# A change to a kernel

A Trainium2 kernel in raw Bass. Each change is traced through the code before it is run; then its result is given, and at the end why.

## The inputs

From the reference program:

~~~python
kernel_name = 'mk_gnn_preln_d2_gnn_r8_997d68'
~~~

The reference program's inputs, by name, type and shape:

~~~text
x: float32 [6250, 128]
src: int32 [100000]
dst: int32 [100000]
edge_attr_128: float32 [100000, 128]
L0_gnn_W1: float32 [2, 128, 128]
L0_gnn_b1: float32 [2, 128]
L0_gnn_gamma: float32 [2, 128]
L0_gnn_beta: float32 [2, 128]
L0_gnn_W2: float32 [2, 128, 128]
L0_gnn_b2: float32 [2, 128]
L1_gnn_w1a: float32 [128, 128]
L1_gnn_b1a: float32 [128]
L1_gnn_w1b: float32 [128, 128]
L1_gnn_b1b: float32 [128]
L1_gnn_eps1: float32 []
L1_gnn_w2a: float32 [128, 128]
L1_gnn_b2a: float32 [128]
L1_gnn_w2b: float32 [128, 128]
L1_gnn_b2b: float32 [128]
L1_gnn_eps2: float32 []
~~~

## The kernel

This version passes the check below. Parts that the changes do not touch are left out, as marked.

~~~python
from contextlib import ExitStack
from itertools import accumulate, groupby
from math import sqrt
import concourse.bass as bass
from concourse import mybir
ALU = mybir.AluOpType
ACT = mybir.ActivationFunctionType
AX_X = mybir.AxisListType.X
F32 = mybir.dt.float32
I32 = mybir.dt.int32
I16 = mybir.dt.int16
F16 = mybir.dt.float16
BF16 = mybir.dt.bfloat16
U8 = mybir.dt.uint8
P = 128
NODES = 6250
EDGES = 100000
D = 128
ROW_BYTES = 4 * D
# ... lines 20 to 30 left out
BLOCKS = -(-NODES // P)
PADDED = BLOCKS * P
ACC = PADDED + WIN
GB = 4
GROUPS = -(-BLOCKS // GB)
# ... lines 36 to 66 left out
UNIT_OF = [k for k, n in enumerate(UNIT_SIZES) for _ in range(n)]
# ... lines 68 to 96 left out
    layer, k = divmod(n, TURNS)
# ... lines 98 to 100 left out
def slot_chunks(n, u):
    chunks = turn_chunks(n)
    return [c for i, c in enumerate(chunks) if 1 + i * (SLOTS - 1) // len(chunks) == u]
# ... lines 104 to 138 left out
LAYERS = 4
# ... lines 140 to 142 left out
assert CB % 2 == 0 and CB - IOTA <= IOTA <= 1024 and MOST_CHUNKS <= CELL_RING and EPP * D == 512
assert CBANKS == 4 and UPG * CW <= 512 and HALF_B * UPG >= CELL_RING * BLOCKS // 2
def group_blocks(g):
    return range(g * GB, min((g + 1) * GB, BLOCKS))
def group_cols(g):
    return g * GB * P, len(group_blocks(g)) * P
# ... lines 149 to 151 left out
def gnn_kernel(nc, x, src, dst, edge_attr, W1, b1, gamma, beta, W2, b2,
               w1a, b1a, w1b, b1b, eps1, w2a, b2a, w2b, b2b, eps2, out):
    with ExitStack() as ctx:
        ctx.enter_context(nc.allow_non_contiguous_dma(reason="columns of biases"))
        def sb(name, shape, dt=F32):
            return ctx.enter_context(nc.sbuf_tensor(name, shape, dt))
        def sem(name):
            return ctx.enter_context(nc.semaphore(name))
        count_store = nc.dram_tensor("count_store", [KEPT, P, CB], F16, kind="Internal").ap()
        table = nc.dram_tensor("node_table", [PADDED, D], F32, kind="Internal").ap()
        ident = sb("ident", [P, P])
        iota_c = sb("iota_c", [P, IOTA], I16)
        round_off = sb("round_off", [P, BLOCKS + 1])
        ones_row = sb("ones_row", [1, P])
        half_rows = sb("half_rows", [1, 2, P])
        w_first = sb("w_first", [P, LAYERS, D])
        w_second = sb("w_second", [P, LAYERS, D])
        bias_first = sb("bias_first", [P, LAYERS])
        bias_second = sb("bias_second", [P, LAYERS])
# ... lines 171 to 176 stand in the diff
        hid = sb("hid", [P, PADDED])
        raw = hid[:, 0:4 * SUP].bitcast(I32).rearrange("p (t e) -> p t e", t=4)
        flt = hid[:, 4 * SUP:8 * SUP].rearrange("p (t e) -> p t e", t=4)
        src_c = hid[:, 8 * SUP:8 * SUP + CHUNKS].bitcast(I32).rearrange("p (s j) -> p s j", j=EPP)
        src_hi = hid[:, 8 * SUP + CHUNKS:8 * SUP + 2 * CHUNKS].bitcast(I32).rearrange("p (s j) -> p s j", j=EPP)
        edge_cell = hid[:, 8 * SUP:8 * SUP + CHUNKS]
        RAW0 = 8 * SUP + 3 * CHUNKS + SUPERS
        raw_stats = hid[:, RAW0:RAW0 + 6 * RAW_CHUNKS].rearrange("p (c k) -> p c k", k=6)
        raw_tmp = hid[:, RAW0 + 6 * RAW_CHUNKS:RAW0 + 9 * RAW_CHUNKS].rearrange("p (k c) -> p k c", k=3)
        raw_neg_mean = hid[:, RAW0 + 9 * RAW_CHUNKS:RAW0 + 10 * RAW_CHUNKS]
        raw_var = hid[:, RAW0 + 10 * RAW_CHUNKS:RAW0 + 11 * RAW_CHUNKS]
        raw_rstd = hid[:, RAW0 + 11 * RAW_CHUNKS:RAW0 + 12 * RAW_CHUNKS]
# ... lines 189 to 192 left out
        base_f = hid[0:1, 8 * SUP + 3 * CHUNKS:8 * SUP + 3 * CHUNKS + SUPERS]
        pair_f = sb("pair_f", [1, PAIRED])
        spare = hid[0:1, 0:4 * SUP]
# ... lines 196 to 209 left out
        rows_x = sb("rows_x", [P, BLOCKS, D])
        rows_h = sb("rows_h", [P, BLOCKS, D])
        acc = sb("acc", [P, ACC])
        hid_rows = hid[:, :].rearrange("p (b d) -> p b d", d=D)
# ... lines 214 to 224 left out
        xg = sb("xg", [P, XG, SLOTS, EPP, D])
        raw_idx = sb("raw_idx", [P, RAW_TURNS, SLOTS, EPP], I32)
        first_i = sb("first_i", [1, 2, WINDOWS], I32)
        hot = hid[:, 0:2 * SLOTS * EPP * WIN].rearrange("p (q u j w) -> p q u j w", q=2, u=SLOTS, j=EPP)
        late_hot = rows_h[:, :, :].rearrange("p b d -> p (b d)")[:, 0:2 * SLOTS * EPP * WIN].rearrange(
# ... lines 230 to 233 left out
        counts = [cell_room[:, 0:UPG * HALF_B * CW].rearrange("p (s c) -> p s c", s=UPG),
                  hid[:, :].bitcast(F16)[:, 0:UPG * (BLOCKS - HALF_B) * CW].rearrange("p (s c) -> p s c", s=UPG)]
        row_slot = sb("row_slot", [P, EPP * D])
        row_slots = [row_slot[:, :], hid[:, PADDED - EPP * D:PADDED]]
        product = row_slot[:, 0:UPG * CW].rearrange("p (s c) -> p s c", s=UPG)
        count_out = sb("count_out", [P, 2, CB], F16)
        xp_room = sb("xp_room", [P, BLOCKS * PARTS * D], BF16)
        xp = xp_room[:, :].rearrange("p (b q d) -> p b q d", q=PARTS, d=D)
        w_rows = xp_room[:, 0:8 * D].bitcast(F32).rearrange("p (k d) -> p k d", d=D)
        src_hot = xp_room[:, 8 * D:(8 + 2 * MOST_HOTS) * D].bitcast(F16).rearrange("p (h j d) -> p h j d", h=2, d=D)
        LN0 = (8 + 2 * MOST_HOTS) * D
        ln_stats = xp_room[:, LN0:LN0 + 12 * BLOCKS].bitcast(F32).rearrange("p (b k) -> p b k", k=6)
        RING0 = LN0 + 5 * D
        ea = xp_room[:, RING0:RING0 + 2 * RING * SLOTS * EPP * D].bitcast(F32).rearrange(
            "p (t u j d) -> p t u j d", t=RING, u=SLOTS, j=EPP)
        psG = ctx.enter_context(nc.psum_tensor("psG", [P, 4, 512], F32))
        psA = ctx.enter_context(nc.psum_tensor("psA", [P, 4, 512], F32))
        iota_bank = psG[:, 2, :].bitcast(I16)
        ea_stage = psG[:, 3, 0:EPP * D]
        params_loaded = sem("params_loaded")
# ... lines 254 to 286 left out
        bias_added = sem("bias_added")
        rows_ready = sem("rows_ready")
        table_written = sem("table_written")
        cols_turned = sem("cols_turned")
        cols_ready = sem("cols_ready")
        first_done = sem("first_done")
        hid_ready = sem("hid_ready")
        bn_var_ready = sem("bn_var_ready")
        bn_std_ready = sem("bn_std_ready")
        bn_ready = sem("bn_ready")
        act_ready = sem("act_ready")
# ... lines 298 to 303 stand in the diff
        rest_ready = sem("rest_ready")
        mid_ready = sem("mid_ready")
        parts_ready = sem("parts_ready")
        firsts_ready = [sem(f"firsts_ready{q}") for q in range(2)]
        slots_opened = sem("slots_opened")
        bn_step = sem("bn_step")
        out_written = sem("out_written")
        raw_var_ready = sem("raw_var_ready")
        raw_std_ready = sem("raw_std_ready")
        raw_centred = sem("raw_centred")
        raw_step = sem("raw_step")
# ... lines 315 to 332 left out
        cells_ready = sem("cells_ready")
        cells_used = sem("cells_used")
        count_evicted = sem("count_evicted")
        count_stored = [sem(f"count_stored{h}") for h in range(2)]
        idx_ready = [sem(f"idx_ready{q}") for q in range(2)]
        row_gathered = [[sem(f"row_gathered{q}_{h}") for h in range(WINDOWS)] for q in range(2)]
        counts_loaded = [sem(f"counts_loaded{h}") for h in range(2)]
        reduced = [sem(f"reduced{q}") for q in range(2)]
        added = sem("added")
        counts_used = [sem(f"counts_used{h}") for h in range(2)]
        products_out = sem("products_out")
# ... lines 344 to 350 stand in the diff
        CHUNK_ROWS = ((0, FIRST), (1, COUNTED - FIRST))
        STAT_COLS = ((0, 0, 0, 3, 2, 0), (1, 0, 3, 1, 0, 256), (2, 1, 0, 1, 1, 256), (3, 1, 1, 3, 3, 0))
        CHUNK_COLS = (((0, 0), (3, 400)), ((2, 0), (3, 432)))
        def load_rounds(eng):
            eng.wait_ge(rounds_ready, 1)
            return eng.value_load(plan_i[0:1, 0:1], min_val=1, max_val=BLOCKS)
        def load_plan(eng):
            eng.wait_ge(plan_ready, 2)
            return (eng.value_load(plan_i[0:1, 1:2], min_val=0, max_val=SKIP),
                    eng.value_load(plan_i[0:1, 2:3], min_val=LEFT_PAIRS, max_val=TURNS // 2),
# ... lines 361 to 384 left out
        def _(sp):
            for n in range(RAW_TURNS):
                e0 = n * SLOTS * SUP
                sp.dma_start(raw_idx[:, n, :, :],
                             src[e0:e0 + SLOTS * SUP].rearrange("(u p j) -> p u j", p=P, j=EPP)).then_inc(raw_listed[n], 16)
            for g in range(0, GROUPS, 2):
                b0, nb = g * GB, len(group_blocks(g))
                if g < GROUPS - 1:
                    sp.dma_start(rows_x[:, b0:b0 + nb, :],
                                 x[b0 * P:(b0 + nb) * P, :].rearrange("(b p) d -> p b d", p=P)).then_inc(x_loaded[g], 16)
                else:
                    sp.wait_ge(pad_cleared, 1)
                    sp.dma_start(rows_x[0:LAST_BLOCK, b0, :], x[b0 * P:NODES, :]).then_inc(x_loaded[g], 16)
            half = FIRST * SUP
            sp.dma_start(raw[:, 2, :], dst[0:half].rearrange("(s e) -> s e", e=SUP)).then_inc(dst_loaded, 16)
            sp.dma_start(raw[0:SECOND - 1, 3, :],
                         dst[half:half + (SECOND - 1) * SUP].rearrange("(s e) -> s e", e=SUP)).then_inc(dst_loaded, 16)
            sp.dma_start(raw[SECOND - 1:SECOND, 3, :],
                         dst[TAIL_START:EDGES].rearrange("(s e) -> s e", s=1)).then_inc(dst_loaded, 16)
            for l in range(2):
                sp.dma_start(w_first[:, l, :], W1[l]).then_inc(params_loaded, 16)
                sp.dma_start(w_second[:, l, :], W2[l]).then_inc(params_loaded, 16)
                for dst_col, a in ((bias_first[:, l:l + 1], b1), (bias_second[:, l:l + 1], b2),
                                   (bn_gamma[:, l:l + 1], gamma), (bn_beta[:, l:l + 1], beta)):
                    sp.dma_start(dst_col, a[l:l + 1, :].rearrange("o d -> d o")).then_inc(params_loaded, 16)
            for k, a in enumerate((w1a, w1b, w2a, w2b)):
# ... lines 411 to 416 stand in the diff
                             a.rearrange("(o e) -> o e", o=1).broadcast_to((P, 1))).then_inc(params_loaded, 16)
            def load_turn(n):
                t, slots, last = attributes_of(n)
                sp.dma_start(ea[:, t, 0:SLOTS - 1, :, :].rearrange("p u j d -> p u (j d)"), slots).then_inc(ea_loaded[t], 16)
                sp.dma_start(ea[:, t, SLOTS - 1, :, :].rearrange("p j d -> p (j d)"), last).then_inc(ea_loaded[t], 16)
            def gather_rows(layer, t):
                for k, p, groups in row_runs(row_work(t)[0:BY_SYNC], ROW_LOAD):
                    if p < ROW_STEP:
                        sp.wait_ge(table_written, 16 * GROUPS * (layer + 1))
                        sp.wait_ge(summed, buffer_free(layer, k))
                    _, rows = nc.values_load_multi_w_load_instructions(
                        row_list(k, p, groups), [mybir.EngineType.SP], min_val=0, max_val=(NODES - 1) * ROW_BYTES,
                        skip_runtime_bounds_check_because="the load checks its address against the table itself")
                    for i, row in enumerate(rows):
                        r, j = p + i // EPP, i % EPP
                        sp.dma_start(row_slots[row_buffer(layer, k)][r:r + 1, j * D:(j + 1) * D].bitcast(U8),
                                     row_bytes(row)).then_inc(row_landed[k], 16)
            def store_table(version):
                for g in range(GROUPS):
                    b0, nb = g * GB, len(group_blocks(g))
                    sp.wait_ge(rows_ready, version * LG + g + 1)
                    sp.dma_start(table_b[:, b0:b0 + nb, :], rows_h[:, b0:b0 + nb, :]).then_inc(table_written, 16)
# ... lines 439 to 441 left out
            def load_half(layer, k, h):
                group = 0 if isinstance(k, int) else sp.snap(k * use).with_bounds(min_val=0, max_val=LEFT_PAIRS)
                n = sp.snap(k + groups_before(layer, pairs) + 1)
                b = (slice(0, HALF_B * CW), slice(HALF_B * CW, CB))[h]
                sp.wait_ge(counts_used[h], n)
                sp.dma_start(counts[h][:, :, :],
                             count_store[bass.DynSlice(group * UPG, UPG), :, b].rearrange("s p c -> p s c")
                             ).then_inc(counts_loaded[h], 16)
            def load_counts(layer):
                sp.wait_ge(parts_ready, (layer - 1) * NSPLIT)
                load_half(layer, 0, 1)
                with sp.Fori(0, pairs) as k:
# ... lines 454 to 457 left out
            for k, used in enumerate(ROW_TURNS):
                e0 = (used * SLOTS + ROW_SLOT) * SUP
                sp.dma_start(idx[16 * k:16 * (k + 1), :, :, :].rearrange("p q u j -> p (q u j)"),
# ... lines 461 to 463 left out
            rounds = load_rounds(sp)
            sp.wait_ge(rows_scaled, 1)
# ... lines 466 to 468 left out
            skipped, pairs, use = load_plan(sp)
            sp.wait_ge(cells_used, USED_AFTER[-1])
            sp.wait_ge(hot_set[1], sp.snap(rounds * TURNS + 1))
            for h in range(2):
                sp.wait_ge(count_stored[h], 16 * len(range(h, UNITS, 2)))
# ... lines 474 to 479 left out
            for g in range(GROUPS):
                b0, nb = g * GB, len(group_blocks(g))
                sp.wait_ge(rows_ready, LAYERS * LG + g + 1)
                if g < GROUPS - 1:
                    sp.dma_start(out[b0 * P:(b0 + nb) * P, :].rearrange("(b p) d -> p b d", p=P),
                                 rows_h[:, b0:b0 + nb, :]).then_inc(out_written, 16)
                else:
                    sp.dma_start(out[b0 * P:NODES, :], rows_h[0:LAST_BLOCK, b0, :]).then_inc(out_written, 16)
            sp.wait_ge(out_written, 16 * GROUPS)
        @block.gpsimd
        def _(pool):
# ... lines 491 to 505 left out
            for layer in range(2):
                if layer == 1:
                    pool.wait_ge(table_written, 16 * GROUPS * 2)
                for n in range(layer * TURNS, (layer + 1) * TURNS):
                    if n < RAW_TURNS:
                        pool.wait_ge(raw_listed[n], 16)
                    elif n == RAW_TURNS:
                        pool.wait_ge(src_ready, 2)
                        pool.wait_ge(table_written, 16 * GROUPS)
# ... lines 515 to 528 left out
            for layer in range(2, LAYERS):
                pool.wait_ge(table_written, 16 * GROUPS * (layer + 1))
                def turn(k, q):
# ... lines 532 to 534 left out
                    pool.sem_inc(slots_opened, 1)
# ... lines 536 to 546 left out
        def _(act):
            act.sem_inc(products_out, 1)
# ... lines 549 to 555 left out
            for g in range(1, GROUPS, 2):
                b0, nb = g * GB, len(group_blocks(g))
                act.dma_start(rows_x[:, b0:b0 + nb, :],
                              x[b0 * P:(b0 + nb) * P, :].rearrange("(b p) d -> p b d", p=P)).then_inc(x_loaded[g], 16)
            for half in range(2):
                rows = (FIRST, SECOND)[half]
                act.wait_ge(src_turned, half + 1)
                act.copy(src_all[:, half * FIRST:half * FIRST + rows, :].rearrange("p s j -> p j s"),
                         psG[:, half, :].rearrange("p (j s) -> p j s", j=EPP)[:, :, 0:rows]).then_inc(src_ready, 1)
            def norm_rows(q, version):
                act.wait_ge(ln_var_ready, q + 1)
                act.activation(ln_rstd[:, :], ln_var[:, :], ACT.Sqrt, bias=small_eps[:, 0:1]).then_inc(ln_std_ready, 1)
                if version > 0:
                    act.wait_ge(table_written, 16 * LG * version)
                for g in range(CENTRED[q]):
                    for b in group_blocks(g):
                        last = act.activation(rows_h[:, b, :], rows_x[:, b, :], ACT.Relu, bias=ln_neg_mean[:, b:b + 1])
                    last.then_inc(centred, 1)
            def centre_raw(n):
                act.wait_ge(raw_var_ready, n + 1)
                act.activation(raw_rstd, raw_var, ACT.Sqrt, bias=small_eps[:, 0:1]).then_inc(raw_std_ready, 1)
                for u in range(SLOTS):
                    for j in range(EPP):
                        c = u * EPP + j
                        last = act.activation(xg[:, n, u, j, :], xg[:, n, u, j, :], ACT.Relu, bias=raw_neg_mean[:, c:c + 1])
# ... lines 581 to 599 left out
                if u == 0:
                    act.wait_ge(ea_loaded[n % RING], 32 * (n // RING + 1))
                act.copy(ea_stage, ea[:, n % RING, u, :, :].rearrange("p j d -> p (j d)")).then_inc(ea_staged, 1)
            loaded = []
            def gather_rows(layer, n, u):
                half, second = divmod(u, 2)
                at = BY_SYNC + sum(map(sum, ACT_GROUPS[:half]))
                most = sum(ACT_GROUPS[half])
                if not second:
                    loaded.clear()
                    for k, p, groups in row_runs(row_work(n % TURNS)[at:at + most], most):
                        if p < ROW_STEP:
                            act.wait_ge(table_written, 16 * GROUPS * (layer + 1))
                            act.wait_ge(summed, buffer_free(layer, k))
                        _, rows = nc.values_load_multi_w_load_instructions(
                            row_list(k, p, groups), [mybir.EngineType.Activation], min_val=0, max_val=(NODES - 1) * ROW_BYTES,
                            skip_runtime_bounds_check_because="the load checks its address against the table itself")
                        loaded.extend((k, p + i // EPP, i % EPP, row) for i, row in enumerate(rows))
                first = ACT_GROUPS[half][0] * EPP
                for k, r, j, row in loaded[first:] if second else loaded[:first]:
                    act.dma_start(row_slots[row_buffer(layer, k)][r:r + 1, j * D:(j + 1) * D].bitcast(U8),
                                  row_bytes(row)).then_inc(row_landed[k], 16)
            def messages(n, slots):
                half = ea[:, n % RING, slots[0]:slots[-1] + 1, :, :].rearrange("p u j d -> p (u j d)")
                act.activation(half, half, ACT.Relu).then_inc(msg_ready, 1)
            def edges(layer):
# ... lines 626 to 675 left out
            def split_features(layer):
                for c in range(NSPLIT + 1):
                    if c < NSPLIT:
                        a, b = SPLIT[c]
                        act.wait_ge(rows_ready, (layer + 1) * LG)
                        act.activation(xp[:, a:b, 0, :], rows_h[:, a:b, :], ACT.Copy,
                                       scale=use_counts[:, 0:1]).then_inc(hi_ready, 1)
                    if c > 0:
                        a, b = SPLIT[c - 1]
                        act.wait_ge(rest_ready, (layer - 2) * NSPLIT + c)
                        act.copy(xp[:, a:b, 1, :], hid_rows[:, a:b, :]).then_inc(mid_ready, 1)
            def hidden(layer, g):
                c0, w = group_cols(g)
                act.wait_ge(first_done, layer * LG + g + 1)
                bank = g % 4 if layer != 2 else g % 2
                act.activation(hid[:, c0:c0 + w], psG[:, bank, 0:w], ACT.Identity if layer < 2 else ACT.Relu,
                               bias=bias_first[:, layer:layer + 1]).then_inc(hid_ready, 1)
            def second_out(layer, g):
                c0, w = group_cols(g)
# ... lines 695 to 700 stand in the diff
                    act.wait_ge(table_written, 16 * LG * (1, None, 3)[layer])
                act.wait_ge(rows_turned, layer * LG + g + 1)
                bank = g % 4 if layer != 2 else 2 + g % 2
                act.copy(rows_h[:, b0:b0 + nb, :], psG[:, bank, 0:nb * P].rearrange("p (b d) -> p b d", d=D)
                         ).then_inc(rows_ready, 1)
            def mlp(layer):
                if layer < 2:
                    for g in range(GROUPS):
                        hidden(layer, g)
                    act.wait_ge(bn_var_ready, layer + 1)
                    act.activation(bn_std[:, :], bn_mv[:, 1:2], ACT.Sqrt, bias=small_eps[:, 0:1]).then_inc(bn_std_ready, 1)
                    act.wait_ge(bn_ready, layer + 1)
                    act.wait_ge(hid_ready, (layer + 1) * LG)
                behind = (LAG + 2, LAG - 1, 2 * LAG + 1, 0)[layer]
                for g in range(GROUPS + behind):
                    if g < GROUPS and layer < 2:
                        c0, w = group_cols(g)
                        act.activation(hid[:, c0:c0 + w], hid[:, c0:c0 + w], ACT.Relu, bias=bn_shift[:, 0:1],
# ... lines 719 to 725 stand in the diff
            for g in range(GROUPS):
                c0, w = group_cols(g)
                act.wait_ge(cols_turned, g + 1)
                act.copy(acc[:, c0:c0 + w], psG[:, g % 4, 0:w]).then_inc(cols_ready, 1)
            centre_raw(0)
            act.wait_ge(weights_turned, 1)
            for k in range(4):
                dst_w = (w_first, w_second)[k % 2]
                act.copy(dst_w[:, 2 + k // 2, :], psG[:, 1, k * P:(k + 1) * P]).then_inc(weights_ready, 1)
            centre_raw(1)
            act.wait_ge(params_loaded, PARAMS)
# ... lines 737 to 750 left out
        def _(dve):
# ... lines 752 to 756 left out
            dve.sem_inc(added, 1)
# ... lines 758 to 761 left out
            def stats_of(g):
                for b in group_blocks(g):
                    last = nc.vector.bn_stats(ln_stats[:, b, :], rows_x[:, b, :])
                return last
            def norm_rows(q):
                mean = lambda k: ln_stats[:, :, 3 * k + 1]
                sq = lambda k: ln_stats[:, :, 3 * k + 2]
                nc.vector.tensor_tensor(ln_tmp[:, 0, :], mean(0), mean(1), ALU.add)
                nc.vector.tensor_tensor(ln_tmp[:, 1, :], mean(0), mean(1), ALU.subtract)
                link(nc.vector.tensor_tensor(ln_tmp[:, 2, :], sq(0), sq(1), ALU.add))
# ... lines 772 to 774 left out
                nc.vector.scalar_tensor_tensor(out=ln_var[:, :], in0=ln_tmp[:, 2, :], scalar=1.0 / D,
                                               in1=ln_var[:, :], op0=ALU.mult, op1=ALU.add).then_inc(ln_var_ready, 1)
                for g in range(CENTRED[q], GROUPS):
                    for b in group_blocks(g):
                        last = nc.vector.tensor_scalar(rows_h[:, b, :], rows_x[:, b, :], ln_neg_mean[:, b:b + 1], 0.0,
                                                       ALU.add, ALU.max)
# ... lines 781 to 784 left out
                for g in range(GROUPS + LAG):
                    if g < GROUPS:
                        b0, nb = g * GB, len(group_blocks(g))
                        if g < CENTRED[q]:
                            dve.wait_ge(centred, q * CENTRED[0] + g + 1)
                        nc.vector.tensor_tensor(rows_h[:, b0:b0 + nb, :], rows_h[:, b0:b0 + nb, :],
                                                ln_rstd[:, b0:b0 + nb].unsqueeze(2).broadcast_to((P, nb, D)),
                                                ALU.mult).then_inc(rows_ready, 1)
                    if q == 1 and g >= LAG:
                        c0, w = group_cols(g - LAG)
                        dve.wait_ge(cols_turned, LG + g - LAG + 1)
                        nc.vector.tensor_scalar(acc[:, c0:c0 + w], psG[:, (g - LAG) % 4, 0:w], one_eps[:, 0:1], None,
                                                ALU.mult).then_inc(cols_ready, 1)
            def raw_statistics(n):
# ... lines 799 to 806 left out
                nc.vector.tensor_tensor(raw_tmp[:, 0, :], mean(0), mean(1), ALU.add)
                nc.vector.tensor_tensor(raw_tmp[:, 1, :], mean(0), mean(1), ALU.subtract)
                link(nc.vector.tensor_tensor(raw_tmp[:, 2, :], sq(0), sq(1), ALU.add))
# ... lines 810 to 812 left out
                nc.vector.scalar_tensor_tensor(out=raw_var, in0=raw_tmp[:, 2, :], scalar=1.0 / D,
                                               in1=raw_var, op0=ALU.mult, op1=ALU.add).then_inc(raw_var_ready, 1)
            def raw_sums(n):
# ... lines 816 to 819 left out
                for u in range(SLOTS):
                    dve.wait_ge(raw_centred, n * SLOTS + u + 1)
                    for j in range(EPP):
                        c = u * EPP + j
                        last = nc.vector.scalar_tensor_tensor(
                            out=ea[:, n, u, j, :], in0=xg[:, n, u, j, :], scalar=raw_rstd[:, c:c + 1],
                            in1=ea[:, n, u, j, :], op0=ALU.mult, op1=ALU.add)
                    last.then_inc(summed, 1)
            def window_add(window, first, width):
                cols = acc[:, bass.DynSlice(first, width)]
                return nc.vector.tensor_tensor(cols, cols, window, ALU.add)
# ... lines 831 to 834 left out
            def clear_windows(layer):
                if layer == 0:
                    dve.wait_ge(weights_ready, 4)
                dve.wait_ge(rows_ready, (layer + 1) * LG)
                nc.vector.memset(psG[:, 0:2, :], 0.0).then_inc(windows_cleared, 1)
# ... lines 840 to 842 left out
            def first_columns(q):
                dve.sem_inc(windows_opened, 1)
                return [dve.value_load(first_i[0:1, q, h:h + 1], min_val=0, max_val=NODES) for h in range(WINDOWS)]
            def add_windows(layer, q, uses, adds):
# ... lines 847 to 849 left out
                for h, first in enumerate(firsts):
                    dve.wait_ge(window_added, dve.snap(adds + h + 1))
                    window_add(psG[:, q, h * WIN:(h + 1) * WIN], first, WIN).then_inc(window_added, 1)
# ... lines 853 to 856 left out
            def set_windows(n, r, rows, iota):
                q, super0 = n % 2, (n % TURNS) * SLOTS
                pair0 = super0 // 2
                nc.vector.tensor_scalar(first_i[:, q, :], pair_f[:, pair0:pair0 + WINDOWS],
                                        round_off[0:1, bass.DynSlice(r, 1)], float(NODES),
                                        ALU.add, ALU.min).then_inc(firsts_set[q], 1)
                loc = loc_all[:, super0:super0 + SLOTS, :].rearrange("p s j -> p (s j)")
                nc.vector.scalar_tensor_tensor(
                    out=rows.rearrange("p u j w -> p (u j) w"),
                    in0=loc.unsqueeze(2).broadcast_to((P, SLOTS * EPP, WIN)),
                    scalar=round_off[:, bass.DynSlice(r, 1)],
                    in1=iota[:, 0:WIN].unsqueeze(1).broadcast_to((P, SLOTS * EPP, WIN)),
                    op0=ALU.subtract, op1=ALU.is_equal).then_inc(hot_set[q], 1)
            def chunk_rows(n):
# ... lines 871 to 876 left out
                elif hots(n) > 2:
                    dve.wait_ge(cells_used, USED_AFTER[[c for t in range(n - RAW_TURNS) for c in turn_chunks(t)][-1]])
                def rows_hot(at, c0, c1):
                    return nc.vector.tensor_tensor(
                        src_hot[:, slot, at:at + c1 - c0, :],
                        iota_bank[:, 0:P].unsqueeze(1).broadcast_to((P, c1 - c0, P)),
                        src_lo_all[:, c0:c1].unsqueeze(2).broadcast_to((P, c1 - c0, P)), ALU.is_equal)
                last = rows_hot(0, chunks[0], chunks[-1] + 1)
                if parted(chunks):
                    for i, c in enumerate(parted(chunks)):
# ... lines 887 to 889 left out
                    for i, c in enumerate(parted(chunks)):
# ... lines 891 to 893 left out
            def chunk_cells(c):
                if c >= CELL_RING:
                    dve.wait_ge(cells_used, USED_AFTER[c - CELL_RING])
                for c0, c1 in CELL_PARTS:
                    nc.vector.tensor_scalar(cells[:, c % CELL_RING, c0:c1], iota_bank[:, 0:c1 - c0],
                                            float(c0), cell_all[:, c:c + 1], ALU.add, ALU.is_equal
                                            ).then_inc(cells_ready, 1)
            def slot_sum(n, u):
# ... lines 902 to 909 left out
                nc.vector.tensor_tensor(ea[:, n % RING, u, :, :].rearrange("p j d -> p (j d)"), ea_stage, rows,
                                        ALU.add).then_inc(summed, 1)
            def choose_plan():
# ... lines 913 to 919 left out
                nc.vector.tensor_scalar(plan_i[:, 2:3], plan_f[:, 3:4], -float(SKIP // 2), float(TURNS // 2), ALU.mult,
                                        ALU.add).then_inc(plan_ready, 1)
            def edges(layer):
                clear_windows(layer)
                final = (layer + 1) * TURNS - 1
                for n in range(layer * TURNS, final + 1):
# ... lines 926 to 941 left out
                    elif n == 1:
# ... lines 943 to 954 left out
            def add_late_windows(q, uses, adds, firsts):
                dve.wait_ge(reduced[q], dve.snap(uses + 1))
                for h, first in enumerate(firsts):
                    dve.wait_ge(added, dve.snap(adds + (h + 1)))
                    window_add(psG[:, q, h * WIN:(h + 1) * WIN], first, WIN).then_inc(added, 1)
            def late_windows(layer, k, q):
# ... lines 961 to 964 left out
                with dve.Fori(0, rounds) as r:
                    uses = dve.snap(m + r)
                    add_late_windows(q, uses, dve.snap(r * WINDOWS + a), late_columns(q, uses))
                    nc.vector.tensor_scalar(first_i[:, q, :], pair_f[:, bass.DynSlice(pair0, WINDOWS)],
                                            round_off[0:1, bass.DynSlice(r, 1)], float(NODES),
                                            ALU.add, ALU.min).then_inc(firsts_ready[q], 1)
                    loc = loc_all[:, bass.DynSlice(super0, SLOTS), :].rearrange("p s j -> p (s j)")
                    nc.vector.scalar_tensor_tensor(
                        out=late_hot[:, q, :, :], in0=loc.unsqueeze(2).broadcast_to((P, SLOTS * EPP, WIN)),
                        scalar=round_off[:, bass.DynSlice(r, 1)],
                        in1=iota_bank[:, 0:WIN].unsqueeze(1).broadcast_to((P, SLOTS * EPP, WIN)),
                        op0=ALU.subtract, op1=ALU.is_equal).then_inc(hot_ready[q], 1)
            def add_units(layer, k, adds):
# ... lines 978 to 981 left out
                for w, first in enumerate(firsts):
                    dve.wait_ge(added, dve.snap(adds + (w + 1)))
                    window_add(product[:, w, :], first, CW).then_inc(added, 1)
            def counted_edges(layer):
                dve.wait_ge(table_written, 16 * LG * (layer + 1))
                nc.vector.memset(psG[:, 0:2, :], 0.0).then_inc(windows_cleared, 1)
# ... lines 988 to 992 left out
                if layer == 3:
                    nc.vector.tensor_tensor(rows_x[:, :, :], rows_x[:, :, :],
                                            bias_last[:, :].unsqueeze(1).broadcast_to((P, BLOCKS, D)),
                                            ALU.add).then_inc(bias_added, 1)
# ... lines 997 to 1006 left out
            def split_features(layer):
                for c in range(NSPLIT + 1):
                    if c < NSPLIT:
                        a, b = SPLIT[c]
                        dve.wait_ge(hi_ready, (layer - 2) * NSPLIT + c + 1)
                        nc.vector.scalar_tensor_tensor(out=hid_rows[:, a:b, :], in0=rows_h[:, a:b, :],
# ... lines 1013 to 1019 left out
            def mlp(layer):
                if layer < 2:
                    for g in range(GROUPS):
                        c0, _ = group_cols(g)
                        dve.wait_ge(hid_ready, layer * LG + g + 1)
                        last = nc.vector.bn_stats(bn_stats[:, g, :], hid[:, c0:c0 + real_cols(g)])
# ... lines 1026 to 1036 left out
                if layer == 1:
                    for g in range(GROUPS + 1):
                        if g < GROUPS:
                            b0, nb = g * GB, len(group_blocks(g))
                            dve.wait_ge(rows_turned, layer * LG + g + 1)
                            nc.vector.tensor_tensor(rows_x[:, b0:b0 + nb, :], rows_x[:, b0:b0 + nb, :],
                                                    psG[:, g % 4, 0:nb * P].rearrange("p (b d) -> p b d", d=D), ALU.add
                                                    ).then_inc(resid_ready, 1)
                        if g > 0:
                            dve.wait_ge(resid_ready, g)
                            last = stats_of(g - 1)
                    link(last)
                elif layer == 3:
                    dve.wait_ge(table_written, 16 * LG * LAYERS)
                    dve.wait_ge(bias_added, 1)
                    for g in range(GROUPS):
                        b0, nb = g * GB, len(group_blocks(g))
                        dve.wait_ge(second_done, layer * LG + g + 1)
                        nc.vector.tensor_tensor(rows_h[:, b0:b0 + nb, :], rows_x[:, b0:b0 + nb, :],
# ... lines 1056 to 1061 stand in the diff
                            c0, w = group_cols(g)
                            dve.wait_ge(second_done, layer * LG + g + 1)
                            nc.vector.tensor_scalar(acc[:, c0:c0 + w], psA[:, g % 4, 0:w],
                                                    bias_second[:, layer:layer + 1], 0.0,
                                                    ALU.add, ALU.max).then_inc(next_ready, 1)
                        if layer == 2 and g >= behind:
                            c0, w = group_cols(g - behind)
                            dve.wait_ge(rows_turned, layer * LG + g - behind + 1)
                            nc.vector.tensor_scalar(acc[:, c0:c0 + w], acc[:, c0:c0 + w], one_eps[:, 1:2], None,
                                                    ALU.mult).then_inc(acc_scaled, 1)
            dve.wait_ge(pad_cleared, 1)
# ... lines 1073 to 1090 left out
            for h, rows in halves:
                dve.wait_ge(loc_turned, h + 1)
                nc.vector.tensor_copy(loc_all[:, h * FIRST:h * FIRST + rows, :].rearrange("p s j -> p j s"),
                                      psG[:, 2 + h, :].rearrange("p (j s) -> p j s", j=EPP)[:, :, 0:rows]
# ... lines 1095 to 1100 left out
            link(nc.vector.tensor_tensor(last_f[:, :], base_f[:, :], psA[0:1, 1, 0:SUPERS], ALU.add))
# ... lines 1102 to 1109 left out
            link(nc.vector.tensor_reduce(plan_f[:, 1:2], reached_f[:, :], AX_X, ALU.add))
# ... lines 1111 to 1124 left out
            for k0, nk, c0, m in UNIT_RUNS:
                nc.vector.tensor_copy(cell_shift_f[:, c0:c0 + nk * m].rearrange("o (u c) -> o u c", c=m),
                                      unit_f[:, k0:k0 + nk].unsqueeze(2).broadcast_to((1, nk, m))).then_inc(unit_step, 1)
            nc.vector.tensor_copy(unit_i[:, :], unit_f).then_inc(unit_step, 1)
            dve.wait_ge(unit_step, len(STAT_COLS) + 2 * len(UNIT_RUNS) + 1)
            nc.vector.tensor_tensor(cell_shift_f.rearrange("o (s j) -> o s j", j=2 * EPP),
                                    base_f[:, 0:COUNTED].unsqueeze(2).broadcast_to((1, COUNTED, 2 * EPP)),
# ... lines 1132 to 1134 left out
            for h, rows in CHUNK_ROWS:
                bank, at = CHUNK_COLS[0][h]
                nc.vector.tensor_copy(src_c[:, h * FIRST:h * FIRST + rows, :].rearrange("p s j -> p j s"),
                                      psG[:, bank, at:at + EPP * rows].rearrange("p (j s) -> p j s", j=EPP)).then_inc(src_cells, 1)
# ... lines 1139 to 1143 left out
            for h, rows in CHUNK_ROWS:
                bank, at = CHUNK_COLS[1][h]
                part = slice(h * FIRST, h * FIRST + rows)
                nc.vector.scalar_tensor_tensor(
                    out=cell_all[:, :].rearrange("p (s j) -> p j s", j=EPP)[:, :, part],
                    in0=src_hi.rearrange("p s j -> p j s")[:, :, part], scalar=float(CW),
                    in1=psG[:, bank, at:at + EPP * rows].rearrange("p (j s) -> p j s", j=EPP),
                    op0=ALU.mult, op1=ALU.add).then_inc(src_cells, 1)
            dve.wait_ge(src_cells, 6)
            dve.wait_ge(cell_shift_turned, 2)
            for bank in range(2):
                part = slice(bank * 512, min(CHUNKS, (bank + 1) * 512))
                nc.vector.tensor_tensor(cell_all[:, part], cell_all[:, part], psA[:, bank, 0:part.stop - part.start],
                                        ALU.add).then_inc(src_cells, 1)
            dve.wait_ge(src_cells, 8)
            nc.vector.scalar_tensor_tensor(out=edge_cell, in0=src_hi.rearrange("p s j -> p (s j)"), scalar=-float(CW),
                                           in1=cell_all[:, :], op0=ALU.mult, op1=ALU.add).then_inc(fit_step, 1)
# ... lines 1161 to 1163 left out
            link(nc.vector.tensor_tensor(loc_all[:, :, :], loc_all[:, :, :],
                                         psG[:, 1, 0:SUPERS].unsqueeze(2).broadcast_to((P, SUPERS, EPP)), ALU.add))
            link(nc.vector.memset(loc_all[0:OVERLAP // EPP, SUPERS - 1, :], -1.0))
            dve.wait_ge(params_loaded, PARAMS)
            for k in range(2):
                link(nc.vector.tensor_scalar(one_eps[:, k:k + 1], eps_col[:, k:k + 1], 1.0, None, ALU.add))
# ... lines 1170 to 1174 left out
            for q in range(2):
                dve.sem_inc(firsts_set[q], 1)
                dve.sem_inc(firsts_ready[q], 1)
            dve.sem_inc(window_added, 1)
            dve.wait_ge(more_consts, 7)
            for layer in range(LAYERS):
                if layer in (0, 2):
                    dve.wait_ge(cols_ready, (layer // 2 + 1) * LG)
                    dve.wait_ge(consts_made, 4)
                elif layer == 1:
                    skipped, pairs, use = load_plan(dve)
                    dve.wait_ge(next_ready, 1 * LG)
                else:
                    dve.wait_ge(acc_scaled, LG)
# ... lines 1189 to 1197 left out
        def _(pe):
            for q in range(2):
                pe.sem_inc(scattered[q], 1)
                pe.sem_inc(reduced[q], 1)
            for h in range(2):
                pe.sem_inc(counts_used[h], 1)
            pe.wait_ge(consts_made, 4)
            def turn_indices(tables, ready, bank0, done):
                for h, rows in ((0, FIRST), (1, SECOND)):
                    pe.wait_ge(ready, h + 1)
                    for j in range(EPP):
                        last = nc.tensor.transpose(psG[:, bank0 + h, j * P:j * P + rows],
# ... lines 1210 to 1213 left out
            def turn_rows(q):
                for g in range(GROUPS):
                    pe.wait_ge(rows_ready, (0, 2)[q] * LG + g + 1)
                    if g >= 4:
                        pe.wait_ge(cols_ready, q * LG + g - 3)
                    for k, b in enumerate(group_blocks(g)):
                        last = nc.tensor.transpose(psG[:, g % 4, k * P:(k + 1) * P], rows_h[:, b, :], ident[:, :])
                    last.then_inc(cols_turned, 1)
            def build_counts(n):
                chunks = turn_chunks(n)
                for i, c in enumerate(chunks):
# ... lines 1225 to 1240 left out
            def edge_windows(layer, n):
                q, t = n % 2, n % RING
                rows = last_hot if n == (layer + 1) * TURNS - 1 else hot[:, q, :, :, :]
                with pe.Fori(0, rounds) as r:
                    pe.wait_ge(hot_set[q], pe.snap(rounds * (n // 2) + r + (spare_sets(layer, q) + 1)))
                    pe.wait_ge(window_added, pe.snap((rounds * n + r) * WINDOWS + (layer * 2 * WINDOWS + WINDOWS + 1)))
                    for h, slots in enumerate(HALVES):
                        pe.wait_ge(msg_ready, n * WINDOWS + h + 1)
                        for u in slots:
                            for j in range(EPP):
                                last = nc.tensor.matmul(
                                    psG[:, q, h * WIN:(h + 1) * WIN], ea[:, t, u, j, :], rows[:, u, j, :],
                                    start=(u == slots[0] and j == 0), stop=(u == slots[-1] and j == EPP - 1))
                    last.then_inc(scattered[q], 1)
            def edges(layer):
                for n in range(layer * TURNS, (layer + 1) * TURNS):
# ... lines 1257 to 1260 left out
                    elif n == RAW_TURNS:
# ... lines 1262 to 1264 left out
            def multiply_counts(layer, k, h):
# ... lines 1266 to 1272 left out
                for i, b in enumerate(blocks):
# ... lines 1274 to 1277 left out
            def late_windows(layer, k, q):
# ... lines 1279 to 1281 left out
                with pe.Fori(0, rounds) as r:
                    pe.wait_ge(hot_ready[q], pe.snap(m + r))
                    for h, slots in enumerate(HALVES):
                        pe.wait_ge(row_gathered[q][h], landed)
                        for u in slots:
                            for j in range(EPP):
                                last = nc.tensor.matmul(
                                    psG[:, q, h * WIN:(h + 1) * WIN], xg[:, q, u, j, :], late_hot[:, q, u * EPP + j, :],
# ... lines 1290 to 1296 left out
                    multiply_counts(layer, k + 1, 0)
                    late_windows(layer, k, 1)
                    multiply_counts(layer, k + 1, 1)
                    late_windows(layer, k + 1, 0)
            def mlp(layer):
                if layer < 2:
                    pe.wait_ge(window_added, pe.snap(rounds * ((layer + 1) * TURNS * WINDOWS) + ((layer + 1) * 2 * WINDOWS + 1)))
                    pe.wait_ge(count_evicted, LAYER_UNITS[layer])
                else:
                    pe.wait_ge(added, pe.snap(adds_before(layer + 1, pairs, rounds) + 1))
# ... lines 1307 to 1312 stand in the diff
                        if g >= LAG:
                            to_rows(layer, g - LAG, (g - LAG) % 4, 4)
                elif layer == 2:
                    for g in range(GROUPS + 2 * LAG):
                        if g < GROUPS:
                            first_product(layer, g, g % 2, 2)
                        if LAG <= g < GROUPS + LAG:
                            second_product(layer, g - LAG)
                        if g >= 2 * LAG:
                            to_rows(layer, g - 2 * LAG, 2 + g % 2, 2)
                else:
# ... lines 1324 to 1327 left out
                            last_product(layer, g - LAG)
            def first_product(layer, g, bank, banks):
                c0, w = group_cols(g)
                if g >= banks:
                    pe.wait_ge(hid_ready, layer * LG + g - banks + 1)
                nc.tensor.matmul(psG[:, bank, 0:w], w_first[:, layer, :], acc[:, c0:c0 + w],
                                 start=True, stop=True).then_inc(first_done, 1)
            def second_product(layer, g):
                c0, w = group_cols(g)
                pe.wait_ge(act_ready if layer < 2 else hid_ready, layer * LG + g + 1)
                if g >= 4:
# ... lines 1339 to 1344 stand in the diff
                    pe.wait_ge(rows_ready, LAYERS * LG + g - 3)
                for k, b in enumerate(group_blocks(g)):
                    last = nc.tensor.matmul(psA[:, g % 4, k * P:(k + 1) * P], hid[:, b * P:(b + 1) * P],
                                            w_second[:, layer, :], start=True, stop=True)
                last.then_inc(second_done, 1)
            def to_rows(layer, g, bank, banks):
                pe.wait_ge(next_ready, layer * LG + g + 1)
                if g >= banks:
                    pe.wait_ge(resid_ready if layer == 1 else rows_ready, {0: 1, 1: 0, 2: 3}[layer] * LG + g - banks + 1)
                else:
                    pe.wait_ge(hid_ready, (layer + 1) * LG if layer < 2 else layer * LG + g + 1)
                for k, b in enumerate(group_blocks(g)):
                    last = nc.tensor.transpose(psG[:, bank, k * P:(k + 1) * P], acc[:, b * P:(b + 1) * P], ident[:, :])
                last.then_inc(rows_turned, 1)
            turn_rows(0)
            pe.wait_ge(params_loaded, PARAMS)
            pe.wait_ge(cols_ready, LG)
            for k in range(4):
                last = nc.tensor.transpose(psG[:, 1, k * P:(k + 1) * P], w_rows[:, k, :], ident[:, :])
# ... lines 1364 to 1381 left out
            nc.tensor.matmul(psG[:, 1, 0:SUPERS], ones_row[0:1, :], shift_f[0:1, :], start=True, stop=True
                             ).then_inc(shift_turned, 1)
            pe.wait_ge(loc_ready, 2)
            for k in range(2):
                for h, rows in CHUNK_ROWS:
                    bank, at = CHUNK_COLS[k][h]
                    for j in range(EPP):
                        last = nc.tensor.transpose(psG[:, bank, at + j * rows:at + (j + 1) * rows],
# ... lines 1390 to 1416 left out
def kernel(**inputs):
# ... lines 1418 to 1427 left out
    out = nc.dram_tensor("out_dram", (NODES, D), F32, kind="ExternalOutput").ap()
# ... lines 1429 to 1431 left out
~~~

## The check

Each version is built for the chip and then run in the instruction-level simulator with its race detector on. The run must end, and the outputs must be finite and agree with the reference within bounds. A version can fail by a data race, a semaphore race, a deadlock, NaN or inf, wrong values, a read of memory that it has not written, or a refusal by the build. The simulator fills memory that was never written with NaN and refuses most reads of bytes that still belong to an earlier tile. The race detector takes semaphore waits and drains, with what follows from them, as order. Queue order serves between TensorE's matmuls and transposes, except in the row-tile case below; on another engine it does not order a compute instruction's write after an earlier compute instruction's read, whatever the distance. It also counts as data races, when nothing orders them, two engines on one PSUM bank and 32-partition quadrant, reads included; two matmuls from different row tiles of one tiling mode into one bank and quadrant; and two Pool instructions in which different Q7 cores both read or both write the same 16 partitions, the cores being counted from each operand's start partition. A wait on an engine's compute instruction covers its earlier compute instructions. Most reads of SBUF or PSUM bytes last written under another tensor's name are refused, padding included.

## Change 1, to the kernel above

~~~diff
--- before.py
+++ after.py
@@ -171,6 +171,7 @@
         bn_gamma = sb("bn_gamma", [P, 2])
         bn_beta = sb("bn_beta", [P, 2])
         bias_last = sb("bias_last", [P, D])
+        bias_rows = sb("bias_rows", [P, D])
         eps_col = sb("eps_col", [P, 2])
         one_eps = sb("one_eps", [P, 2])
         small_eps = sb("small_eps", [P, 1])
@@ -298,6 +299,8 @@
         second_done = sem("second_done")
         next_ready = sem("next_ready")
         rows_turned = sem("rows_turned")
+        rows_biased = sem("rows_biased")
+        odd_rows_cut = sem("odd_rows_cut")
         acc_scaled = sem("acc_scaled")
         resid_ready = sem("resid_ready")
         hi_ready = sem("hi_ready")
@@ -344,7 +347,7 @@
         hot_ready = [sem(f"hot_ready{q}") for q in range(2)]
         table_b = table.rearrange("(b p) d -> p b d", p=P)
         LG = GROUPS
-        PARAMS = 16 * (2 * 6 + 4 + 3 + 1 + 2)
+        PARAMS = 16 * (2 * 6 + 4 + 3 + 1 + 1 + 2)
         CENTRED = (GROUPS - 4, GROUPS)
         LAG = 2
         NSPLIT = len(SPLIT)
@@ -411,6 +414,7 @@
                 sp.dma_start(w_rows[:, k, :], a).then_inc(params_loaded, 16)
             for dst_col, a in ((bias_first[:, 2:3], b1a), (bias_second[:, 2:3], b1b), (bias_first[:, 3:4], b2a)):
                 sp.dma_start(dst_col, a.rearrange("(d o) -> d o", o=1)).then_inc(params_loaded, 16)
+            sp.dma_start(bias_rows[:, :], b2[0:1, :].broadcast_to((P, D))).then_inc(params_loaded, 16)
             sp.dma_start(bias_last[:, :], b2b.rearrange("(o d) -> o d", o=1).broadcast_to((P, D))).then_inc(params_loaded, 16)
             for k, a in enumerate((eps1, eps2)):
                 sp.dma_start(eps_col[:, k:k + 1],
@@ -695,6 +699,15 @@
                 act.wait_ge(second_done, layer * LG + g + 1)
                 act.activation(acc[:, c0:c0 + w], psA[:, g % 4, 0:w], ACT.Relu,
                                bias=bias_second[:, layer:layer + 1]).then_inc(next_ready, 1)
+            def rows_cut(g):
+                b0, nb = g * GB, len(group_blocks(g))
+                if g % 2 == 0:
+                    act.wait_ge(rows_biased, g + 1)
+                    act.activation(rows_h[:, b0:b0 + nb, :], rows_h[:, b0:b0 + nb, :], ACT.Relu).then_inc(rows_ready, 1)
+                else:
+                    act.wait_ge(rows_ready, LG + g)
+                    act.wait_ge(odd_rows_cut, g // 2 + 1)
+                    act.sem_inc(rows_ready, 1)
             def rows_out(layer, g):
                 b0, nb = g * GB, len(group_blocks(g))
                 if g == 0:
@@ -719,7 +732,9 @@
                                        scale=bn_scale[:, 0:1]).then_inc(act_ready, 1)
                     elif g < GROUPS:
                         hidden(layer, g)
-                    if g >= behind and layer != 3:
+                    if g >= behind and layer == 0:
+                        rows_cut(g - behind)
+                    elif g >= behind and layer != 3:
                         (second_out if layer == 1 else rows_out)(layer, g - behind)
             act.wait_ge(consts_made, 4)
             norm_rows(0, 0)
@@ -1056,6 +1071,20 @@
                                                 psA[:, g % 4, 0:nb * P].rearrange("p (b d) -> p b d", d=D), ALU.add
                                                 ).then_inc(rows_ready, 1)
                 else:
+                    if layer == 0:
+                        dve.wait_ge(table_written, 16 * LG)
+                        for g in range(GROUPS):
+                            b0, nb = g * GB, len(group_blocks(g))
+                            dve.wait_ge(rows_turned, g + 1)
+                            nc.vector.tensor_tensor(rows_h[:, b0:b0 + nb, :],
+                                                    psG[:, g % 4, 0:nb * P].rearrange("p (b d) -> p b d", d=D),
+                                                    bias_rows[:, :].unsqueeze(1).broadcast_to((P, nb, D)), ALU.add
+                                                    ).then_inc(rows_biased, 1)
+                            if g >= 2 and g % 2 == 0:
+                                b0 = (g - 1) * GB
+                                dve.wait_ge(rows_biased, g)
+                                nc.vector.tensor_scalar(rows_h[:, b0:b0 + GB, :], rows_h[:, b0:b0 + GB, :], 0.0, None,
+                                                        ALU.max).then_inc(odd_rows_cut, 1)
                     behind = LAG + 1
                     for g in range(GROUPS + (behind if layer == 2 else 0)):
                         if g < GROUPS:
@@ -1307,6 +1336,13 @@
                 if layer < 2:
                     for g in range(GROUPS):
                         first_product(layer, g, g % 4, 4)
+                    if layer == 0:
+                        pe.wait_ge(hid_ready, LG)
+                        for g in range(GROUPS):
+                            rows_product(g)
+                        for g in range(GROUPS):
+                            second_product(layer, g)
+                        return
                     for g in range(GROUPS + LAG):
                         if g < GROUPS:
                             second_product(layer, g)
@@ -1339,6 +1375,14 @@
                     pe.wait_ge(next_ready, layer * LG + g - 3)
                 nc.tensor.matmul(psA[:, g % 4, 0:w], w_second[:, layer, :], hid[:, c0:c0 + w],
                                  start=True, stop=True).then_inc(second_done, 1)
+            def rows_product(g):
+                pe.wait_ge(act_ready, g + 1)
+                if g >= 4:
+                    pe.wait_ge(rows_biased, g - 3)
+                for k, b in enumerate(group_blocks(g)):
+                    last = nc.tensor.matmul(psG[:, g % 4, k * P:(k + 1) * P], hid[:, b * P:(b + 1) * P],
+                                            w_second[:, 0, :], start=True, stop=True)
+                last.then_inc(rows_turned, 1)
             def last_product(layer, g):
                 pe.wait_ge(hid_ready, layer * LG + g + 1)
                 if g >= 4:
~~~

### Trace

1. Hunks in order.
   - New SBUF `bias_rows` [128,128] F32, 512 bytes per partition.
   - New semaphores `rows_biased` and `odd_rows_cut`.
   - `PARAMS` goes from 16*22 to 16*23.
   - SP gains one broadcast DMA of `b2[0:1, :]`.
   - ACT gains `rows_cut(g)`, used in layer 0 in place of `rows_out`.
   - DVE gains a layer 0 loop over `psG` and `rows_h`, ahead of the `psA` to `acc` loop.
   - PE layer 0 runs all `rows_product`, then all `second_product`, then returns, so `to_rows(0, ·)` is gone.
   - `rows_product` writes `psG[:, g % 4]` and increments `rows_turned`.

2. Sizes: BLOCKS = ceil(6250/128) = 49, PADDED = 6272, GROUPS = 13. Groups 0..11 have four blocks and group 12 has one.

3. Does `PARAMS` match? Loads are 2*6 + 4 + 3 + 1 (`bias_rows`) + 1 (`bias_last`) + 2 = 23. `dve.wait_ge(params_loaded, PARAMS)` precedes the layers, so `bias_rows` is written before its first read. The source form is the usual [1,D] row broadcast to [P,D]; repeating a DMA source is allowed. The SBUF total cannot be formed from the printed lines, and growth is 512 bytes.

4. Does `rows_product` compute the same thing? The stationary operand is `hid[:, b*P:(b+1)*P]` (features by nodes) and the moving one is `w_second[:, 0, :]` (features by outputs), so each result is nodes by outputs, the transpose of what `second_product` gives. Bias lies along the free axis, which `bias_rows` supplies, and a max with 0 follows. Four matmuls with `start=True` share a bank. The Trainium skill's PSUM page says `first_mm` clears bits and not data, and none of these accumulates, so earlier columns survive.

5. `psG` on entry: `first_product` filled it and ACT `hidden` read it. `pe.wait_ge(hid_ready, LG)` needs all 13 reads. Reuse: at g=4 PE waits `rows_biased` 1 (bank 0 read); at g=12 it waits 9, and group 8 in bank 0 is the ninth. The DVE read waits `rows_turned` g+1. No two engines meet on a bank here.

6. New DVE operands: `tensor_tensor` has one PSUM input and one SBUF input, an SBUF output, all F32. That is legal. `tensor_scalar` with max against 0.0 in place on SBUF is also legal.

7. Odd groups on DVE: at g=2 it handles group 1 after `rows_biased` 2, which is a completion wait for groups 0 and 1. At g=6 it handles group 5 after 6. At g=12 it handles group 11 after 12, four blocks wide. That is six increments of `odd_rows_cut`; ACT asks for 1 at g=1 and 6 at g=11. The counts agree.

8. Can the `rows_ready` increments pass each other? Start is 13. At g=0 the activation gives 14. At g=1 ACT waits 13+1=14, then `odd_rows_cut` 1, then `sem_inc` gives 15. At g=2 the activation gives 16. At g=11 it waits 24 and gives 25; g=12 gives 26. Each sequencer increment comes after completion of the preceding activation, and each activation issues after the preceding increment. SP's table store of an odd group therefore inherits the DVE write through ACT's wait.

9. Overwriting `rows_h` while version 0 is being stored? `rows_out` had the wait on 16*LG; DVE now has `dve.wait_ge(table_written, 16 * LG)` before its first write. ACT's in-place pass follows `rows_biased`, so it inherits it. PE's `turn_rows(0)` reads precede `cols_ready`, on which DVE waits at the top of layer 0.

10. Deadlock? ACT has `behind` = 4. At step 4 it produces `act_ready` 5 and then cuts group 0. At step 5 it produces `act_ready` 6 and cuts group 1, which needs DVE's trip g=2 and therefore `rows_product(2)`, `act_ready` 3. At step 15 it cuts group 11, needing `rows_product(12)`, `act_ready` 13, already given at step 12. PE's `rows_biased` waits depend on DVE, which never waits on ACT in that loop. Afterwards `second_product` at g=4 waits `next_ready` 1 from DVE's second loop. All advance.

11. What went with the removed `to_rows(0, g)`? It waited `next_ready` 13 on PE, and put `rows_ready` 26 after every `second_product`. Neither now holds: `rows_ready` 26 can come while `second_product` still reads `hid` and DVE still reads `psA`.

12. Who relied on that for `hid`? DVE writes `hot` in layer 1, but first does `dve.wait_ge(next_ready, 1 * LG)`, which needs `second_done` 13. That closes `hot`, and the `acc` window adds as well.

13. Row gathers: `row_slots[1]` is `hid[:, 5760:6272]`, read by `second_product(0, 11)` and `(0, 12)`. A first gather in layer 1 waits `table_written` 416 and `summed` at `buffer_free(layer, k)`. The first no longer implies those reads are done. If k=0 takes buffer 0, a gather into buffer 1 comes later in the turns, behind SP or ACT waits on layer 1 progress, and that progress comes from DVE after `next_ready` 13 or from PE after its products. `row_buffer`, `buffer_free`, `ROW_TURNS` and the SP loop are left out, so this neither closes nor fails on printed lines. It is the chief risk.

14. `psA`: at g=12 PE waits `next_ready` 9, so groups 9..12 may still be in DVE reads when PE leaves. `build_counts` in layer 1 consumes `cells`, announced by `cells_ready` from DVE. Cells made inside layer 1 follow DVE's wait on `next_ready` 13, which orders the banks. Whether DVE makes any before `mlp(0)` is not printed.

15. `psG` afterwards: DVE's `clear_windows(1)` waits `rows_ready` 26, which through ACT's `rows_biased` 13 covers DVE's own reads, so the memset is ordered after them. ACT's write to `ea_stage` (bank 3) follows its own wait on `rows_biased` 13. PE's `second_product` touches only `psA`.

16. Weighing: arithmetic, counts, banks and the in-place handover all close. The riskiest new overlap is a layer 1 row gather into `hid[:, 5760:6272]` against the late `second_product`; on the DVE side `dve.wait_ge(next_ready, 1 * LG)` closes the matching hazard, and the gathers probably inherit it through turn progress. No printed line shows a failure, so a pass is forecast with real doubt; a data race at that gather, or on `psA`, would be the alternative.

Verdict before the run: it passes the check (chance of passing: 60 in 100).

### Result

The version failed with a data race.

~~~text
RaceCondition: Single-core race (core 0)
READ(hid) without proper synchronization with prior op WRITE(hid) that updates row_landed0 to 8208, but this READ only waited on row_landed0 >= 8192. The prior op is SDMA packets on HWDGE queue of SP (qSPDynamicHW) engines 0 (#1960 on engine 0).
Prior Instruction I-6049 :  SP DMACopy out=[dt.uint8@hid_set+23040:[[25088, 1], [1, 512]], R64[SP_bcreg0_lo:SP_bcreg0_hi]] in=[dt.uint8@node_table_set:R[SP_tmp_load_idx_6016][[512, 1], [1, 512]], R64[SP_bcreg0_lo:SP_bcreg0_hi]] queue=qSPDynamicHW mode=Copy oob_is_err=True cce_op=AluOpType.bypass single_packet=False ant_dge_precooked=True  update:S[row_landed0]+=16
Current Instruction I-39903 :  PE Matmult wait:S[next_ready]>=8 out=[dt.float32@psA_set+1536:[[2048, 128], [1, 512]]] in=[dt.float32@hid_set+5632:[[6272, 128], [1, 512]], dt.float32@w_second_set:[[512, 128], [1, 128]]] start_tensor_calc=True stop_tensor_calc=True tile_size=(128, 128) tile_position=(0, 0)  update:S[second_done]++1
~~~

## Trying a fix

Step 13 names this fault: byte 23040 is column 5760, the second row buffer, and `next_ready` 8 identifies `second_product(0, 11)`. SP's gather queue needs `second_done` 13, and ACT's is given it too, leaving the early table intact. Step 14's possible `psA` overlap stems from the same removed wait, so PE needs `next_ready` 13.

~~~diff
--- before.py
+++ after.py
@@ -429,4 +429,6 @@
                         sp.wait_ge(table_written, 16 * GROUPS * (layer + 1))
                         sp.wait_ge(summed, buffer_free(layer, k))
+                        if layer == 1:
+                            sp.wait_ge(second_done, LG)
                     _, rows = nc.values_load_multi_w_load_instructions(
                         row_list(k, p, groups), [mybir.EngineType.SP], min_val=0, max_val=(NODES - 1) * ROW_BYTES,
@@ -616,4 +618,6 @@
                             act.wait_ge(table_written, 16 * GROUPS * (layer + 1))
                             act.wait_ge(summed, buffer_free(layer, k))
+                            if layer == 1:
+                                act.wait_ge(second_done, LG)
                         _, rows = nc.values_load_multi_w_load_instructions(
                             row_list(k, p, groups), [mybir.EngineType.Activation], min_val=0, max_val=(NODES - 1) * ROW_BYTES,
@@ -1343,4 +1347,5 @@
                         for g in range(GROUPS):
                             second_product(layer, g)
+                        pe.wait_ge(next_ready, LG)
                         return
                     for g in range(GROUPS + LAG):
~~~

`second_done` 13 completes all layer 0 PE reads of `hid`, so neither queue can overwrite them. The products need only earlier `act_ready` increments and DVE's `next_ready`, hence no printed wait cycle. The PE wait likewise orders later `psA` writes after DVE's reads. Increments beyond 13 follow the counted ones. The remaining risk is a left-out piece of `row_runs` that skips the guarded branch, or another consumer that relied on `rows_ready` 26; a pass is likely. Chance of passing: 83 in 100.

The patched version passed the check.

The run confirms that the reported order is supplied; the patched version was not run on a chip. The SP wait cures the fault and gives up SP's gathers into either row buffer beside the late second products. "so PE needs `next_ready` 13" is a guess at left-out lines: no run tested that hunk alone. "need only" is too narrow, since `second_product` also queues behind `rows_product`, which waits on `rows_biased`.

## Why change 1 failed

A semaphore orders a gather after a matmul only if the chain of waits behind it passes through the completion of that matmul or of a later PE instruction. Before the change, `table_written` 416 did so: it needed `rows_ready` 26, hence `to_rows(0, 12)`, which stood behind every second product on PE. The Trainium skill says engines are independent and unsynchronised access is a real hazard, so a chip could overwrite activations before PE reads them.

The trace in hindsight. Steps 11 and 13 reached the lost order and the exact columns, but step 13 leaned on "If k=0 takes buffer 0, a gather into buffer 1 comes later in the turns", and step 16 on "the gathers probably inherit it through turn progress". Neither was checked, and the message shows k=0 writing `hid`.

The printed lines do not give the buffer order, but a pass should not have rested on a guess at it. `row_slots` has two entries, and a buffer's `summed` wait need only cover its previous user, which for the first `hid` gather of layer 1 is likely a layer 0 sum. Step 12's `dve.wait_ge(next_ready, 1 * LG)` orders DVE alone, and a DMA issued by SP or ACT gains from it only if its queue waits, directly or through other engines, on something that DVE signals afterwards.

Step 14's doubt about `psA` was not the reported fault. The patched version restores PE's wait there, so its pass does not tell whether that wait was needed; that depends on which cells DVE makes early, in lines left out.

The counts in steps 3, 5, 7, 8 and 10 hold on recounting.

To carry over. When a producer chain is split so that a "table written" semaphore no longer passes through some matmuls, list every write gated on it, by DMA or by an engine, whose destination aliases what those matmuls read. Check that a chain of waits still leads from their completion to the queue that issues the write, and add a wait where none does.
